# A change to a kernel

A Trainium2 kernel in raw Bass. Each change is traced through the code before it is run; then its result is given, and at the end why.

## The inputs

From the reference program:

~~~python
kernel_name = 'mk_hybrid_d1_jaxref_r4_1c4de5'
~~~

The reference program's inputs, by name, type and shape:

~~~text
L0_attn_a_x: float32 [1, 2048, 512]
L0_attn_a_w_project: float32 [1536, 512]
L0_attn_a_w_out: float32 [512, 512]
L0_attn_b_time_decay: float32 [512]
L0_attn_b_time_first: float32 [512]
L0_attn_b_time_mix_k: float32 [1, 1, 512]
L0_attn_b_time_mix_v: float32 [1, 1, 512]
L0_attn_b_time_mix_r: float32 [1, 1, 512]
L0_attn_b_key_w: float32 [512, 512]
L0_attn_b_value_w: float32 [512, 512]
L0_attn_b_receptance_w: float32 [512, 512]
L0_attn_b_output_w: float32 [512, 512]
L0_ffn_gate_w: float32 [512, 32]
L0_ffn_w_gate: float32 [32, 512, 352]
L0_ffn_w_up: float32 [32, 512, 352]
L0_ffn_w_down: float32 [32, 352, 512]
L0_ffn_sw_gate: float32 [512, 704]
L0_ffn_sw_up: float32 [512, 704]
L0_ffn_sw_down: float32 [704, 512]
~~~

## The kernel

This version passes the check below. Parts that the changes do not touch are left out, as marked.

~~~python
from contextlib import ExitStack
import numpy as np
import concourse.bass as bass
from concourse import mybir
F32 = mybir.dt.float32
F32R = mybir.dt.float32r
BF16 = mybir.dt.bfloat16
I32 = mybir.dt.int32
U32 = mybir.dt.uint32
ALU = mybir.AluOpType
ACT = mybir.ActivationFunctionType
AX = mybir.AxisListType
P = 128
T = 2048
D = 512
KD = D // P
# ... lines 17 to 27 left out
        self.eng, self.sem, self.n = eng, sem, 0
    def step(self, instruction):
        instruction.then_inc(self.sem, 1)
        self.n += 1
    def wait(self):
        self.eng.wait_ge(self.sem, self.n)
    def link(self, instruction):
        self.step(instruction)
        self.wait()
# ... lines 37 to 39 left out
    def sem(self, name):
        self.sems.append(self.nc.alloc_semaphore(name=name))
        return self.sems[-1]
# ... lines 43 to 93 left out
        def sb(name, shape, dt=F32):
            return s.enter_context(nc.sbuf_tensor(name, shape, dt))
# ... lines 96 to 100 left out
        hi = sb("a_hi", [P, NS, BW], F32R)
        lo = sb("a_lo", [P, NS, BW], F32R)
        norm = Norm(k, "a_norm", s)
        p_turn = s.enter_context(nc.psum_tensor("a_p_turn", [P, 2, BW], F32))
# ... lines 105 to 111 left out
        turned = k.sem("a_turned")
# ... lines 113 to 216 left out
def stage_attention(k, ident, values, qk_hi, qk_lo, shift_rows, heads_out):
# ... lines 218 to 237 left out
    with ExitStack() as s:
        def sb(name, shape, dt=F32):
            return s.enter_context(nc.sbuf_tensor(name, shape, dt))
# ... lines 241 to 253 left out
        shift = sb("b_shift", [P, 2, NT])
# ... lines 255 to 260 left out
        p_turn = s.enter_context(nc.psum_tensor("b_p_turn", [P, BW], F32))
# ... lines 262 to 265 left out
        loaded = [k.sem(f"b_stack_loaded{i}") for i in range(2)]
# ... lines 267 to 269 left out
        rows_ready = k.sem("b_rows_ready")
# ... lines 271 to 284 left out
        LOADED = 6 * 16
# ... lines 286 to 293 left out
        with nc.Block() as block:
# ... lines 295 to 422 left out
            def _(pe):
# ... lines 424 to 451 left out
                def products(n, i, m):
# ... lines 453 to 456 left out
                    by, ready = (BY_VECTOR, vector_lo_ready) if m in BY_VECTOR else (BY_POOL, pool_lo_ready)
# ... lines 458 to 493 left out
def stage_attn_out(k, x, wo, ident, heads, resid):
    nc = k.nc
    with ExitStack() as s:
        def sb(name, shape, dt=F32):
            return s.enter_context(nc.sbuf_tensor(name, shape, dt))
        w = sb("c_w", [P, KD, D])
        heads_t = sb("c_heads_t", [P, 2, KD, P])
        p_turn = s.enter_context(nc.psum_tensor("c_p_turn", [P, 2, KD, P], F32))
        p_mm = s.enter_context(nc.psum_tensor("c_p_mm", [P, 2, D], F32))
        x_loaded, w_loaded = k.sem("c_x_loaded"), k.sem("c_w_loaded")
        turned, turned_copied = k.sem("c_turned"), k.sem("c_turned_copied")
# ... lines 505 to 542 left out
E = 32
TOPK = 6
# ... lines 545 to 547 left out
M = 352
SM = 2 * M
FULL = SM // P
# ... lines 551 to 574 stand in the diff
    nc = k.nc
    with ExitStack() as s:
        def sb(what, shape, dt=F32):
            return s.enter_context(nc.sbuf_tensor(f"{name}_{what}", shape, dt))
# ... lines 579 to 585 left out
        NG = 2
        act_gate = sb("act_gate", [P, NG, BW])
        up = sb("up", [P, NG, BW])
        hidden = sb("hidden", [P, 2, FULL + 1, BW])
        down = sb("down", [P, 2, D])
# ... lines 591 to 602 left out
        weight = sb("weight", [P, NT, TOPK])
        chosen = sb("chosen", [P, TOPK, NT, E])
        taken = sb("taken", [P, NT, E])
# ... lines 606 to 612 stand in the diff
        zeros_b = sb("zeros_b", [P, P], BF16)
        base = sb("base", [P, NT, E])
        total = sb("total", [P, E])
        tiles_i = sb("tiles_i", [P, E], I32)
        tiles_f = sb("tiles_f", [P, E])
        ones_e = sb("ones_e", [P, E])
        end = sb("end", [P, E])
        place = sb("place", [P, NT, E])
# ... lines 621 to 624 left out
        tile_of = sb("tile_of", [P, TOPK, NT])
        row_of = sb("row_of", [P, TOPK, NT])
        NR = 3
        row_hot = sb("row_hot", [P, NR, P])
        tile_hot = sb("tile_hot", [P, NR, 2, TILES])
# ... lines 630 to 639 stand in the diff
        p_count = s.enter_context(nc.psum_tensor(f"{name}_p_count", [P, NT, E], F32))
        p_table = s.enter_context(nc.psum_tensor(f"{name}_p_table", [P, 2 * TILES], F32))
        turn_banks = [p_down[:], p_count[:].rearrange("p t e -> p (t e)")]
        def sem(what):
            return k.sem(f"{name}_{what}")
        w_loaded, gate_loaded = sem("w_loaded"), sem("gate_loaded")
        consts, pool_steps, steps = sem("consts"), sem("pool_steps"), sem("vector_steps")
        normed, turned, xT_ready = sem("normed"), sem("turned"), sem("xT_ready")
# ... lines 648 to 654 stand in the diff
        xn_stored, spare_stored = [sem(f"xn_stored{i}") for i in range(2)], sem("spare_stored")
        NF = FULL + 1
# ... lines 657 to 659 left out
        with nc.Block() as block:
            @block.sync
            def _(sp):
                sp.dma_start(wg[:], gate_w).then_inc(gate_loaded, 16)
                sp.dma_start(wup[:], shared_up).then_inc(w_loaded, 16)
                sp.dma_start(wdown[:, 0:FULL, :], shared_down[0:FULL * P, :].rearrange("(c p) d -> p c d", p=P)).then_inc(w_loaded, 16)
                sp.dma_start(wdown[0:TAIL, FULL, :], shared_down[FULL * P:SM, :]).then_inc(w_loaded, 16)
                xn_out, acc_out = rows(xn_rows[0:T, :]), rows(acc_rows[0:T, :])
                sp.wait_ge(consts, N_CONST)
                sp.dma_start(xn_rows[T:ROWS, :], zero_row[:]).then_inc(spare_stored, 16)
# ... lines 670 to 681 left out
            def _(pool):
# ... lines 683 to 685 left out
                pool.memset(zero_row[:], 0.0).then_inc(consts, 1)
                pool.memset(ones_e[:], 1.0).then_inc(consts, 1)
                pool.memset(base[:, 0, :], 0.0).then_inc(consts, 1)
# ... lines 689 to 695 stand in the diff
                pool.affine_select(out=before_b[:], in_=zeros_b[:], compare_op=ALU.is_ge, fill=1.0, base=0,
                                   pattern=[[-1, P]], channel_multiplier=1).then_inc(consts, 1)
                for b in range(NB):
                    for f in range(NF):
# ... lines 700 to 705 left out
                        pool.tensor_tensor(hidden[0:z, b % 2, f, :], act_gate[0:z, n % NG, :], up[0:z, n % NG, :], ALU.mult).then_inc(hidden_ready, 1)
# ... lines 707 to 739 left out
            def _(v):
# ... lines 741 to 792 left out
                v.tensor_copy(place[:], p_count[:]).then_inc(before_read, 1)
                v.wait_ge(total_ready, 1)
                for t in range(1, NT):
                    chain.link(v.tensor_tensor(base[:, t, :], base[:, t - 1, :], p_count[:, t - 1, :], ALU.add))
                chain.link(v.tensor_tensor(total[:], base[:, NT - 1, :], p_count[:, NT - 1, :], ALU.add))
# ... lines 798 to 803 stand in the diff
                chain.link(v.tensor_tensor(place[:], place[:], base[:], ALU.add))
                chain.link(v.tensor_tensor(place[:], place[:], total[:].unsqueeze(1).to_broadcast([P, NT, E]), ALU.add))
                for kk in range(TOPK):
# ... lines 807 to 811 left out
                chain.link(v.scalar_tensor_tensor(row_of[:], tile_of[:], -float(P), slot_f[:], ALU.mult, ALU.add))
                for n, (kk, t) in enumerate(hots):
                    r = n % NR
# ... lines 815 to 822 stand in the diff
                chain.step(v.memset(disp.row_weights[:, TILES:], 0.0))
                chain.link(v.tensor_scalar(unfilled[:], table[:, 0, :], 0.0, spare1[:], ALU.is_equal, ALU.mult))
# ... lines 825 to 849 stand in the diff
                    n = b * NF + f
                    z = size_of(f)
# ... lines 852 to 859 left out
                def shared_block(b):
                    for f in range(NB - 1 if b == 0 else 0, NF):
                        shared_up(b, f)
                    pe.wait_ge(hidden_ready, (b + 1) * NF)
# ... lines 864 to 898 left out
                count = p_count[:].rearrange("p t e -> p (t e)")
                pe.matmul(count, before_b[:], taken_b[:], start=True, stop=True).then_inc(before_ready, 1)
                pe.wait_ge(before_read, 1)
                pe.matmul(count, ones_b[:], taken_b[:], start=True, stop=True).then_inc(total_ready, 1)
                shared_block(1)
                tables(0, len(hots) // 2)
# ... lines 905 to 931 stand in the diff
        p_hid = s.enter_context(nc.psum_tensor(f"{name}_p_hid", [P, MC, P], F32))
# ... lines 933 to 968 stand in the diff
                    pool.tensor_copy(ids_in[:, i:i + 1], disp.row_ids[:, bass.ds(t, 1)]).then_inc(ids_in_ready, 1)
                    pool.wait_ge(ids_in_ready, t + 1)
                    pool.sem_inc(gather_order, 1)
                    pool.indirect_dma_start(out=rows_in[:, i, :], out_offset=None, in_=xn_rows,
                                            in_offset=bass.IndirectOffsetOnAxis(ap=ids_in[:, i:i + 1].bitcast(U32), axis=0)).then_inc(gathered[i], 16)
                def add(t, i):
                    if not (isinstance(t, int) and t == 0):
                        pool.wait_ge(added, t * 16)
# ... lines 977 to 1135 stand in the diff
    K_, V_, R_ = range(3)
    with ExitStack() as s:
        def sb(what, shape, dt=F32):
            return s.enter_context(nc.sbuf_tensor(f"r_{what}", shape, dt))
# ... lines 1140 to 1161 left out
        p_turn = s.enter_context(nc.psum_tensor("r_p_turn", [P, 2, BW], F32))
        p_mm = s.enter_context(nc.psum_tensor("r_p_mm", [P, 4, BW], F32))
        p_out = s.enter_context(nc.psum_tensor("r_p_out", [P, 2, D], F32))
        def sem(what):
            return k.sem(f"r_{what}")
        x_loaded, vec_loaded, w_loaded, wo_loaded = sem("x_loaded"), sem("vec_loaded"), sem("w_loaded"), sem("wo_loaded")
        steps, w_exp, normed, turned, xT_ready = sem("vector_steps"), sem("w_exp"), sem("normed"), sem("turned"), sem("xT_ready")
        scaled, mixed_ready, product, copied = sem("scaled"), sem("mixed_ready"), sem("product"), sem("copied")
        pp_ready, keep_exponent, peak_ready = sem("pp_ready"), sem("keep_exponent"), sem("peak_ready")
        take_exponent, e1_exponent, e2_exponent, ev_ready, weights_ready, e_ready = sem("take_exponent"), sem("e1_exponent"), sem("e2_exponent"), sem("ev_ready"), sem("weights_ready"), sem("e_ready")
        scans_done, fraction_ready, y_ready, pool_steps = sem("scans_done"), sem("fraction_ready"), sem("y_ready"), sem("pool_steps")
# ... lines 1173 to 1177 left out
        with nc.Block() as block:
# ... lines 1179 to 1220 left out
            def _(act):
                def scale_mixes(b, j):
# ... lines 1223 to 1226 left out
                    for c in range(KD):
                        act.activation(mixed[:, n % NMIX, c, :], xT[:, b % 2, c, 1:BW + 1], ACT.Copy,
                                       scale=mix[:, j, c:c + 1]).then_inc(scaled, 1)
# ... lines 1230 to 1411 left out
def on_partitions(w):
    return np.ascontiguousarray(w.reshape(-1, P, w.shape[-1]).transpose(1, 0, 2))
def lay_ffn(inputs):
# ... lines 1415 to 1428 stand in the diff
         ("time_decay", "time_first", "time_mix_k", "time_mix_v", "time_mix_r", "key_w", "value_w", "receptance_w", "output_w")}
    column = lambda v: v.reshape(KD, P).T
    return {
        "mixes": np.ascontiguousarray(np.stack([column(a["time_mix_" + n]) for n in "kvr"], 1)),
        "decay": np.ascontiguousarray(column(a["time_decay"])),
        "first": np.ascontiguousarray(column(a["time_first"])),
# ... lines 1435 to 1443 stand in the diff
        k = Kernel(nc)
        qk_hi, qk_lo = k.dram("qk_hi", [2 * D, T]), k.dram("qk_lo", [2 * D, T])
        shift_rows = k.dram("shift_rows", [2, T])
        ident = ctx.enter_context(nc.sbuf_tensor("ident", [P, P], F32))[:]
        def layer(n, fill):
            xn_rows, acc_rows = k.dram(f"xn_rows{n}", [ROWS, D]), k.dram(f"acc_rows{n}", [ROWS, D])
            with ExitStack() as s:
                disp = Dispatch(k, s, f"disp{n}")
                with ExitStack() as r:
                    resid = r.enter_context(nc.sbuf_tensor(f"resid{n}", [P, NT, D], F32))
# ... lines 1454 to 1460 stand in the diff
            with ExitStack() as s:
                values = s.enter_context(nc.sbuf_tensor("values", [P, NT, D], F32))
                stage_qkv(k, x2, w_project, ident, values, qk_hi, qk_lo)
# ... lines 1464 to 1474 left out
        def load(resid):
            with nc.Block() as block:
                @block.sync
                def _(sp):
                    sp.dma_start(resid[:], rows(time_mixed)).then_inc(resid_loaded, 16)
                    sp.wait_ge(resid_loaded, 16)
# ... lines 1481 to 1487 left out
def kernel(**inputs):
    import concourse.bacc as bacc
    from concourse.bass_utils import run_bass_kernel_spmd
    ffn, rwkv = lay_ffn(inputs), lay_rwkv(inputs)
    x = np.ascontiguousarray(np.asarray(inputs["L0_attn_a_x"]))
    laid_out = {
        "x": x,
# ... lines 1495 to 1501 stand in the diff
    nc = bacc.Bacc("TRN2", target_bir_lowering=False, num_devices=1)
    arrays, args = {}, []
# ... lines 1504 to 1510 left out
~~~

## The check

Each version is built for the chip and then run in the instruction-level simulator with its race detector on. The run must end, and the outputs must be finite and agree with the reference within bounds. A version can fail by a data race, a semaphore race, a deadlock, NaN or inf, wrong values, a read of memory that it has not written, or a refusal by the build. The simulator fills memory that was never written with NaN and refuses most reads of bytes that still belong to an earlier tile.

## Change 1, to the kernel above

~~~diff
--- before.py
+++ after.py
@@ -551,24 +551,29 @@
 TAIL = SM - FULL * P
 MC = -(-M // P)
 MTAIL = M - (MC - 1) * P
-MAX_TILES = (T * TOPK - E) // P + E
-TILES = P
+MIN_TILES = 2
+MAX_TILES = T * TOPK // P + MIN_TILES * E
+TILES = MAX_TILES
 PER_TURN = 6
 MAX_TURNS = -(-(MAX_TILES - 2) // PER_TURN)
-COLUMNS = 2 + MAX_TURNS * PER_TURN + 3
-assert MAX_TILES <= TILES
+AHEAD = 5
+COLUMNS = 2 + MAX_TURNS * PER_TURN + AHEAD + 1
 ROWS = T + P
 UP = KD * 2 * M
 WORDS = UP + MC * D
-SLOTS = 3
+PIECE = WORDS // 2
+RAW = 2
+SPLIT = 3
 class Dispatch:
     def __init__(self, k, scope, name):
         def sb(what, shape, dt):
             return scope.enter_context(k.nc.sbuf_tensor(f"{name}_{what}", shape, dt))
         self.row_ids = sb("row_ids", [P, COLUMNS], I32)
         self.row_weights = sb("row_weights", [P, COLUMNS], F32)
-        self.tile_expert = sb("tile_expert", [1, COLUMNS], I32)
-        self.tile_slot = sb("tile_slot", [1, COLUMNS], I32)
+        self.weights_at = sb("weights_at", [1, COLUMNS], I32)
+        self.piece_from = sb("piece_from", [1, COLUMNS], I32)
+        self.piece_to = sb("piece_to", [1, COLUMNS], I32)
+        self.piece_expert = sb("piece_expert", [1, COLUMNS], I32)
         self.n_turns = sb("n_turns", [1, 1], I32)
         self.release = sb("release", [1, E], I32)
 def stage_router(k, name, ident, resid, gate_w, shared_up, shared_down, xn_rows, acc_rows, disp):
@@ -606,7 +611,7 @@
         taken_b = sb("taken_b", [P, NT * E], BF16)
         iota_e = sb("iota_e", [P, E])
         iota_p = sb("iota_p", [P, P])
-        own_p = sb("own_p", [P, 1])
+        iota_t = sb("iota_t", [P, COLUMNS])
         token1 = sb("token1", [P, NT])
         before_b = sb("before_b", [P, P], BF16)
         ones_b = sb("ones_b", [P, P], BF16)
@@ -630,10 +635,11 @@
         table = sb("table", [P, 2, TILES])
         unfilled = sb("unfilled", [P, TILES])
         spare1 = sb("spare1", [P, 1])
-        ended = sb("ended", [P, E])
-        of_tile = sb("of_tile", [P, 3])
-        third_i = sb("third_i", [P, 1], I32)
-        third_f = sb("third_f", [P, 1])
+        expert_of = sb("expert_of", [1, COLUMNS])
+        begin_of = sb("begin_of", [1, COLUMNS])
+        piece_of = sb("piece_of", [1, COLUMNS])
+        quotient_i = sb("quotient_i", [1, COLUMNS], I32)
+        quotient = sb("quotient", [1, COLUMNS])
         p_mm = s.enter_context(nc.psum_tensor(f"{name}_p_mm", [P, 4, BW], F32))
         p_down = s.enter_context(nc.psum_tensor(f"{name}_p_down", [P, D], F32))
         p_logits = s.enter_context(nc.psum_tensor(f"{name}_p_logits", [P, NT, E], F32))
@@ -648,7 +654,6 @@
         logits_ready, top_ready, exp_ready = sem("logits_ready"), sem("top_ready"), sem("exp_ready")
         taken_ready, before_ready, before_read, total_ready = sem("taken_ready"), sem("before_ready"), sem("before_read"), sem("total_ready")
         hot_ready, hot_used = sem("hot_ready"), sem("hot_used")
-        column_ready, row_ready = sem("column_ready"), sem("row_ready")
         product, gate_act, up_copied, hidden_ready = sem("product"), sem("gate_act"), sem("up_copied"), sem("hidden_ready")
         down_ready, down_copied, acc_ready = sem("down_ready"), sem("down_copied"), sem("acc_ready")
         acc_stored = [sem(f"acc_stored{i}") for i in range(2)]
@@ -689,7 +694,7 @@
                 pool.memset(beaten[:], 0.0).then_inc(consts, 1)
                 pool.iota(iota_e[:], [[1, E]], base=0, channel_multiplier=0, allow_small_or_imprecise_dtypes=True).then_inc(consts, 1)
                 pool.iota(iota_p[:], [[1, P]], base=0, channel_multiplier=0, allow_small_or_imprecise_dtypes=True).then_inc(consts, 1)
-                pool.iota(own_p[:], [[1, 1]], base=0, channel_multiplier=1, allow_small_or_imprecise_dtypes=True).then_inc(consts, 1)
+                pool.iota(iota_t[:], [[1, COLUMNS]], base=0, channel_multiplier=0, allow_small_or_imprecise_dtypes=True).then_inc(consts, 1)
                 pool.iota(spare1[:], [[1, 1]], base=T + 1, channel_multiplier=1, allow_small_or_imprecise_dtypes=True).then_inc(consts, 1)
                 pool.iota(token1[:], [[P, NT]], base=1, channel_multiplier=1, allow_small_or_imprecise_dtypes=True).then_inc(consts, 1)
                 pool.memset(rank[:], 0.0).then_inc(consts, 1)
@@ -798,6 +803,7 @@
                 chain.link(v.tensor_scalar(tiles_i[:], total[:], float(P - 1), None, ALU.add))
                 chain.link(v.tensor_scalar(tiles_i[:], tiles_i[:], 7, None, ALU.arith_shift_right))
                 chain.link(v.tensor_copy(tiles_f[:], tiles_i[:]))
+                chain.link(v.tensor_scalar(tiles_f[:], tiles_f[:], float(MIN_TILES), None, ALU.max))
                 chain.link(v.tensor_tensor_scan(end[:], ones_e[:], tiles_f[:], 0.0, ALU.mult, ALU.add))
                 chain.link(v.tensor_tensor(total[:], end[:], tiles_f[:], ALU.subtract))
                 chain.link(v.tensor_scalar(total[:], total[:], float(P), None, ALU.mult))
@@ -815,8 +821,8 @@
                     if n >= NR:
                         v.wait_ge(hot_used, n - NR + 1)
                     v.tensor_scalar(row_hot[:, r, :], iota_p[:], row_of[:, kk, t:t + 1], None, ALU.is_equal).then_inc(hot_ready, 1)
-                    v.tensor_scalar(tile_hot[:, r, 0, :], iota_p[:], tile_of[:, kk, t:t + 1], token1[:, t:t + 1], ALU.is_equal, ALU.mult).then_inc(hot_ready, 1)
-                    v.tensor_scalar(tile_hot[:, r, 1, :], iota_p[:], tile_of[:, kk, t:t + 1], weight[:, t, kk:kk + 1], ALU.is_equal, ALU.mult).then_inc(hot_ready, 1)
+                    v.tensor_scalar(tile_hot[:, r, 0, :], iota_t[:, 0:TILES], tile_of[:, kk, t:t + 1], token1[:, t:t + 1], ALU.is_equal, ALU.mult).then_inc(hot_ready, 1)
+                    v.tensor_scalar(tile_hot[:, r, 1, :], iota_t[:, 0:TILES], tile_of[:, kk, t:t + 1], weight[:, t, kk:kk + 1], ALU.is_equal, ALU.mult).then_inc(hot_ready, 1)
                 v.wait_ge(hot_used, len(hots))
                 chain.link(v.tensor_copy(table[:].rearrange("p a t -> p (a t)"), p_table[:]))
                 chain.step(v.tensor_copy(disp.row_weights[:, 0:TILES], table[:, 1, :]))
@@ -825,25 +831,43 @@
                 chain.link(v.tensor_tensor(unfilled[:], unfilled[:], table[:, 0, :], ALU.add))
                 chain.step(v.tensor_scalar(disp.row_ids[:, TILES:], spare1[:].to_broadcast([P, COLUMNS - TILES]), -1.0, None, ALU.add))
                 chain.step(v.tensor_scalar(disp.row_ids[:, 0:TILES], unfilled[:], -1.0, None, ALU.add))
-                chain.link(v.tensor_scalar(ended[:], end[:], own_p[:], None, ALU.is_le))
-                chain.link(v.tensor_reduce(of_tile[:, 0:1], ended[:], AX.X, ALU.add))
-                chain.link(v.tensor_scalar(of_tile[:, 0:1], of_tile[:, 0:1], float(E - 1), None, ALU.min))
-                chain.link(v.tensor_scalar(third_i[:], of_tile[:, 0:1], 171.0, None, ALU.mult))
-                chain.link(v.tensor_scalar(third_i[:], third_i[:], 9, None, ALU.arith_shift_right))
-                chain.link(v.tensor_copy(third_f[:], third_i[:]))
-                chain.link(v.scalar_tensor_tensor(of_tile[:, 1:2], third_f[:], -float(SLOTS), of_tile[:, 0:1], ALU.mult, ALU.add))
-                v.tensor_scalar(of_tile[:, 1:2], of_tile[:, 1:2], float(WORDS), None, ALU.mult).then_inc(column_ready, 1)
-                v.wait_ge(row_ready, 1)
-                chain.step(v.tensor_copy(disp.tile_expert[:, 0:TILES], p_table[0:1, 0:TILES]))
-                chain.step(v.tensor_copy(disp.tile_slot[:, 0:TILES], p_table[0:1, TILES:2 * TILES]))
-                chain.step(v.memset(disp.tile_expert[:, TILES:], 0))
-                chain.step(v.memset(disp.tile_slot[:, TILES:], 0))
-                chain.step(v.memset(disp.release[:], 1))
-                chain.wait()
+                compared = chosen[0:1].rearrange("p k t e -> p (k t e)")
+                HALF = -(-COLUMNS // 2)
+                for first in (0, HALF):
+                    n = min(HALF, COLUMNS - first)
+                    ended = compared[:, 0:n * E].rearrange("p (t e) -> p t e", e=E)
+                    ends = end[0:1].unsqueeze(1).to_broadcast([1, n, E])
+                    chain.link(v.tensor_tensor(ended, ends, iota_t[0:1, first:first + n].unsqueeze(2).to_broadcast([1, n, E]), ALU.is_le))
+                    chain.link(v.tensor_reduce(expert_of[:, first:first + n], ended, AX.X, ALU.add))
+                    chain.link(v.tensor_tensor(ended, ended, ends, ALU.mult))
+                    chain.link(v.tensor_reduce(begin_of[:, first:first + n], ended, AX.X, ALU.max))
+                def multiple_of(out, of, modulus, by, add):
+                    scaled, shift = (171.0, 9) if modulus == 3 else (1.0, 1)
+                    chain.link(v.tensor_scalar(quotient_i[:], of, scaled, None, ALU.mult))
+                    chain.link(v.tensor_scalar(quotient_i[:], quotient_i[:], shift, None, ALU.arith_shift_right))
+                    chain.link(v.tensor_copy(quotient[:], quotient_i[:]))
+                    chain.link(v.scalar_tensor_tensor(quotient[:], quotient[:], -float(modulus), of, ALU.mult, ALU.add))
+                    chain.link(v.scalar_tensor_tensor(out[:, 0:COLUMNS - 1], quotient[:, 1:COLUMNS], float(by), add[:, 1:COLUMNS], ALU.mult, ALU.add))
+                chain.link(v.tensor_scalar(expert_of[:], expert_of[:], float(E - 1), None, ALU.min))
+                chain.link(v.tensor_scalar(quotient_i[:], expert_of[:], 171.0, None, ALU.mult))
+                chain.link(v.tensor_scalar(quotient_i[:], quotient_i[:], 9, None, ALU.arith_shift_right))
+                chain.link(v.tensor_copy(quotient[:], quotient_i[:]))
+                chain.link(v.scalar_tensor_tensor(quotient[:], quotient[:], -float(SPLIT), expert_of[:], ALU.mult, ALU.add))
+                chain.link(v.tensor_scalar(disp.weights_at[:], quotient[:], float(WORDS), None, ALU.mult))
+                chain.link(v.tensor_tensor(piece_of[:], iota_t[0:1], begin_of[:], ALU.subtract))
+                chain.link(v.tensor_scalar(piece_of[:], piece_of[:], 1.0, float(PIECE), ALU.min, ALU.mult))
+                chain.link(v.tensor_scalar(expert_of[:], expert_of[:], 1.0, None, ALU.add))
+                for table_row in (disp.piece_from, disp.piece_to, disp.piece_expert):
+                    chain.step(v.memset(table_row[:, COLUMNS - 1:], 0))
+                multiple_of(disp.piece_from, expert_of[:], RAW, WORDS, piece_of)
+                multiple_of(disp.piece_to, expert_of[:], SPLIT, WORDS, piece_of)
+                chain.link(v.tensor_scalar(disp.piece_expert[:, 0:COLUMNS - 1], expert_of[:, 1:COLUMNS], float(E - 1), None, ALU.min))
                 assert PER_TURN == 6 and all(n * 171 >> 10 == n // 6 for n in range(TILES + PER_TURN))
+                assert all(n * 171 >> 9 == n // 3 for n in range(E + 1))
                 chain.link(v.tensor_scalar(disp.n_turns[:], end[0:1, E - 1:E], PER_TURN - 3.0, 171.0, ALU.add, ALU.mult))
                 chain.link(v.tensor_scalar(disp.n_turns[:], disp.n_turns[:], 10, None, ALU.arith_shift_right))
-                chain.link(v.tensor_scalar(disp.release[:, SLOTS:E], end[0:1, 0:E - SLOTS], 1.0, None, ALU.add))
+                chain.step(v.memset(disp.release[:, 0:SPLIT], MIN_TILES))
+                chain.link(v.tensor_scalar(disp.release[:, SPLIT:E], end[0:1, 0:E - SPLIT], float(MIN_TILES), None, ALU.add))
             @block.tensor
             def _(pe):
                 def shared_up(b, f):
@@ -905,27 +929,25 @@
                 shared_block(2)
                 tables(len(hots) // 2, len(hots))
                 shared_block(3)
-                pe.wait_ge(column_ready, 1)
-                for i in range(2):
-                    m = pe.matmul(p_table[0:1, i * TILES:(i + 1) * TILES], of_tile[:, i:i + 1], ident, start=True, stop=True)
-                m.then_inc(row_ready, 1)
-def stage_experts(k, name, ident, up_w, down_w, xn_rows, acc_rows, disp):
+def stage_experts(k, name, ident, weights, xn_rows, acc_rows, disp):
     nc = k.nc
     with ExitStack() as s:
         def sb(what, shape, dt=F32):
             return s.enter_context(nc.sbuf_tensor(f"{name}_{what}", shape, dt))
-        ring = sb("ring", [P, SLOTS * WORDS])
-        rows_in = sb("rows_in", [P, 2, D])
-        rows_t = sb("rows_t", [P, 2, KD, P])
+        NROWS, NY = 6, 3
+        raw = sb("raw", [P, RAW * WORDS])
+        hi = sb("hi", [P, SPLIT * WORDS], F32R)
+        lo = sb("lo", [P, SPLIT * WORDS], F32R)
+        rows_in = sb("rows_in", [P, NROWS, D])
+        rows_hi = sb("rows_hi", [P, 2, KD, P], F32R)
+        rows_lo = sb("rows_lo", [P, 2, KD, P], F32R)
         gate = sb("gate", [P, 2, M])
         hidden = sb("hidden", [P, 2, MC * P])
         hidden_hi = sb("hidden_hi", [P, 2, MC, P], F32R)
         hidden_lo = sb("hidden_lo", [P, 2, MC, P], F32R)
-        down_hi = sb("down_hi", [P, 2, MC, D], F32R)
-        down_lo = sb("down_lo", [P, 2, MC, D], F32R)
-        y = sb("y", [P, 2, D])
-        ids_in = sb("ids_in", [P, 2], I32)
-        ids_out = sb("ids_out", [P, 2], I32)
+        y = sb("y", [P, NY, D])
+        ids_in = sb("ids_in", [P, NROWS], I32)
+        ids_out = sb("ids_out", [P, NY], I32)
         p_turn = s.enter_context(nc.psum_tensor(f"{name}_p_turn", [P, KD, P], F32))
         p_gate = s.enter_context(nc.psum_tensor(f"{name}_p_gate", [P, 2, BW], F32))
         p_up = s.enter_context(nc.psum_tensor(f"{name}_p_up", [P, 2, BW], F32))
@@ -933,36 +955,38 @@
         p_y = s.enter_context(nc.psum_tensor(f"{name}_p_y", [P, 2, D], F32))
         def sem(what):
             return k.sem(f"{name}_{what}")
-        consts, loaded, gathered, turned, rows_ready = sem("consts"), sem("loaded"), [sem(f"gathered{i}") for i in range(2)], sem("turned"), sem("rows_ready")
-        products_ready, gate_ready, hidden_ready, hidden_turned, hidden_copied = sem("products_ready"), sem("gate_ready"), sem("hidden_ready"), sem("hidden_turned"), sem("hidden_copied")
-        hidden_hi_ready, down_hi_ready, down_lo_ready, down_free = sem("hidden_hi_ready"), sem("down_hi_ready"), sem("down_lo_ready"), sem("down_free")
-        down_order = sem("down_order")
+        consts, loaded = sem("consts"), sem("loaded")
+        gathered = [sem(f"gathered{i}") for i in range(NROWS)]
+        turned, rows_hi_ready, rows_lo_ready = sem("turned"), sem("rows_hi_ready"), sem("rows_lo_ready")
+        split_hi_ready, split_done = sem("split_hi_ready"), sem("split_done")
+        products_ready, gate_ready, hidden_ready, hidden_turned = sem("products_ready"), sem("gate_ready"), sem("hidden_ready"), sem("hidden_turned")
+        hidden_hi_ready, hidden_lo_ready = sem("hidden_hi_ready"), sem("hidden_lo_ready")
         tiles_done, y_ready, y_free, added = sem("tiles_done"), sem("y_ready"), sem("y_free"), sem("added")
         ids_in_ready, ids_out_ready = sem("ids_in_ready"), sem("ids_out_ready")
-        slot_free, gather_order, add_order = sem("slot_free"), sem("gather_order"), sem("add_order")
-        LOADED = 3 * 16
+        raw_free, gather_order, add_order, hi_free = sem("raw_free"), sem("gather_order"), sem("add_order"), sem("hi_free")
+        FIRST_PIECES = 3
         def number(eng, ap, most):
             return eng.value_load(ap, min_val=0, max_val=most)
         def turns(eng):
             return number(eng, disp.n_turns[0:1, 0:1], MAX_TURNS)
-        def down_weights(eng, t):
-            at = number(eng, disp.tile_slot[0:1, bass.ds(t, 1)], (SLOTS - 1) * WORDS) + UP
-            whole = (MC - 1) * D
-            return ring[:, bass.ds(at, whole)].rearrange("p (c d) -> p c d", d=D), ring[0:MTAIL, bass.ds(at + whole, D)]
+        def at_tile(eng, table, t, most):
+            return number(eng, table[0:1, bass.ds(t, 1)], most)
+        def in_turn(r, q):
+            return r * PER_TURN + 2 + q
         with nc.Block() as block:
             @block.sync
             def _(sp):
-                with sp.Fori(0, E) as e:
-                    sp.wait_ge(tiles_done, number(sp, disp.release[0:1, bass.ds(e, 1)], TILES))
-                    sp.sem_inc(slot_free, 1)
-                    at = (e % SLOTS) * WORDS
-                    sp.dma_start(ring[:, bass.ds(at, UP)], up_w[bass.ds(e, 1), :, :].rearrange("e p w -> (e p) w")).then_inc(loaded, 16)
-                    sp.dma_start(ring[:, bass.ds(at + UP, (MC - 1) * D)].rearrange("p (c d) -> p c d", d=D),
-                                 down_w[bass.ds(e, 1), 0:(MC - 1) * P, :].rearrange("e (c p) d -> p (e c) d", p=P)).then_inc(loaded, 16)
-                    sp.dma_start(ring[0:MTAIL, bass.ds(at + UP + (MC - 1) * D, D)],
-                                 down_w[bass.ds(e, 1), (MC - 1) * P:M, :].rearrange("e p d -> (e p) d")).then_inc(loaded, 16)
-                    sp.wait_ge(loaded, (e + 1) * LOADED)
-                    sp.sem_inc(slot_free, 1)
+                def load(e, at):
+                    sp.dma_start(raw[:, bass.ds(at, WORDS)], weights[bass.ds(e, 1), :, :].rearrange("e p w -> (e p) w")).then_inc(loaded, 16)
+                for e in range(RAW):
+                    load(e, e * WORDS)
+                    sp.wait_ge(loaded, (e + 1) * 16)
+                with sp.Fori(RAW, E) as e:
+                    sp.wait_ge(split_done, number(sp, disp.release[0:1, bass.ds(e, 1)], TILES + MIN_TILES))
+                    sp.sem_inc(raw_free, 1)
+                    load(e, (e % RAW) * WORDS)
+                    sp.wait_ge(loaded, (e + 1) * 16)
+                    sp.sem_inc(raw_free, 1)
             @block.gpsimd
             def _(pool):
                 def gather(t, i):
@@ -977,159 +1001,177 @@
                         pool.sem_inc(y_free, 1)
                     pool.tensor_copy(ids_out[:, i:i + 1], disp.row_ids[:, bass.ds(t, 1)]).then_inc(ids_out_ready, 1)
                     pool.wait_ge(ids_out_ready, t + 1)
+                    pool.sem_inc(add_order, 1)
                     pool.wait_ge(y_ready, t + 1)
-                    pool.sem_inc(add_order, 1)
                     pool.indirect_dma_start(out=acc_rows, out_offset=bass.IndirectOffsetOnAxis(ap=ids_out[:, i:i + 1].bitcast(U32), axis=0),
                                             in_=y[:, i, :], in_offset=None, compute_op=ALU.add).then_inc(added, 16)
                 n_turns = turns(pool)
                 pool.memset(hidden[:], 0.0).then_inc(consts, 1)
-                pool.sem_inc(y_free, 2)
-                gather(0, 0)
-                gather(1, 1)
+                pool.sem_inc(y_free, NY)
+                for t in range(NROWS):
+                    gather(t, t)
+                add(0, 0)
                 pool.wait_ge(turned, 1)
-                gather(2, 0)
-                pool.wait_ge(turned, 2)
-                gather(3, 1)
-                add(0, 0)
-                pool.wait_ge(turned, 3)
-                gather(4, 0)
+                gather(NROWS, 0)
                 add(1, 1)
                 with pool.Fori(0, MAX_TURNS) as r:
                     with pool.If(r < n_turns):
                         for q in range(PER_TURN):
-                            t, i = r * PER_TURN + 2 + q, q % 2
-                            pool.wait_ge(turned, t + 2)
-                            gather(t + 3, 1 - i)
-                            add(t, i)
-                pool.wait_ge(gathered[0], (n_turns * (PER_TURN // 2) + 3) * 16)
+                            t = in_turn(r, q)
+                            pool.wait_ge(turned, t)
+                            gather(t + AHEAD, (2 + q + AHEAD) % NROWS)
+                            add(t, (2 + q) % NY)
+                pool.wait_ge(gathered[0], (n_turns + 2) * 16)
                 pool.sem_inc(gather_order, 1)
-                pool.wait_ge(gathered[1], (n_turns * (PER_TURN // 2) + 2) * 16)
-                pool.sem_inc(gather_order, 1)
+                for i in range(1, NROWS):
+                    pool.wait_ge(gathered[i], (n_turns + 1) * 16)
+                    pool.sem_inc(gather_order, 1)
                 pool.wait_ge(added, (n_turns * PER_TURN + 2) * 16)
                 pool.sem_inc(add_order, 1)
             @block.scalar
             def _(act):
                 def copy_rows(t, i):
                     act.wait_ge(turned, t + 1)
-                    act.activation(rows_t[:, i, :, :], p_turn[:], ACT.Copy).then_inc(rows_ready, 1)
+                    act.activation(rows_hi[:, i, :, :], p_turn[:], ACT.Copy).then_inc(rows_hi_ready, 1)
                 def silu(t, i):
                     act.wait_ge(products_ready, 2 * t + 1)
                     act.activation(gate[:, i, :], p_gate[:, i, 0:M], ACT.Silu).then_inc(gate_ready, 1)
-                def split_down(t, i):
-                    expert = number(act, disp.tile_expert[0:1, bass.ds(t, 1)], E - 1)
-                    whole, tail = down_weights(act, t)
-                    act.wait_ge(loaded, (expert + 1) * LOADED)
-                    if not (isinstance(t, int) and t == 0):
-                        act.sem_inc(down_free, 1)
-                        act.wait_ge(tiles_done, t)
-                    act.sem_inc(down_free, 1)
-                    act.activation(down_hi[:, i, 0:MC - 1, :], whole, ACT.Copy).then_inc(down_hi_ready, 1)
-                    act.activation(down_hi[0:MTAIL, i, MC - 1, :], tail, ACT.Copy).then_inc(down_hi_ready, 1)
-                def scale_y(t, i):
-                    act.wait_ge(tiles_done, t + 2)
+                def split_next(t):
+                    expert = at_tile(act, disp.piece_expert, t, E - 1)
+                    source = at_tile(act, disp.piece_from, t, RAW * WORDS - PIECE)
+                    place = at_tile(act, disp.piece_to, t, SPLIT * WORDS - PIECE)
+                    act.wait_ge(loaded, (expert + 1) * 16)
+                    act.sem_inc(hi_free, 1)
+                    if not isinstance(t, int):
+                        act.wait_ge(tiles_done, t - 1)
+                        act.sem_inc(hi_free, 1)
+                    act.activation(hi[:, bass.ds(place, PIECE)], raw[:, bass.ds(source, PIECE)], ACT.Copy).then_inc(split_hi_ready, 1)
+                def copy_hidden(t, i):
+                    act.wait_ge(hidden_turned, t + 1)
+                    act.activation(hidden_hi[:, i, :, :], p_hid[:], ACT.Copy).then_inc(hidden_hi_ready, 1)
+                def scale_y(t, i, n):
+                    act.wait_ge(tiles_done, t + 1)
                     act.wait_ge(y_free, t + 1)
-                    act.activation(y[:, i, :], p_y[:, i, :], ACT.Copy, scale=disp.row_weights[:, bass.ds(t, 1)]).then_inc(y_ready, 1)
+                    act.activation(y[:, n, :], p_y[:, i, :], ACT.Copy, scale=disp.row_weights[:, bass.ds(t, 1)]).then_inc(y_ready, 1)
                 n_turns = turns(act)
                 copy_rows(0, 0)
+                act.wait_ge(loaded, 16)
+                for piece in range(2):
+                    act.activation(hi[:, piece * PIECE:(piece + 1) * PIECE], raw[:, piece * PIECE:(piece + 1) * PIECE], ACT.Copy).then_inc(split_hi_ready, 1)
                 copy_rows(1, 1)
-                silu(0, 0)
-                split_down(0, 0)
-                def tile(t, i):
-                    act.wait_ge(products_ready, 2 * t)
-                    copy_rows(t + 1, 1 - i)
-                    silu(t, i)
-                    split_down(t, i)
-                    scale_y(t - 1, 1 - i)
-                tile(1, 1)
+                act.wait_ge(loaded, 32)
+                act.activation(hi[:, WORDS:WORDS + PIECE], raw[:, WORDS:WORDS + PIECE], ACT.Copy).then_inc(split_hi_ready, 1)
+                for t in range(2):
+                    silu(t, t)
+                    split_next(t)
+                    if t >= 1:
+                        scale_y(t - 1, 1 - t, t - 1)
+                    copy_hidden(t, t)
+                    copy_rows(t + 2, t)
                 with act.Fori(0, MAX_TURNS) as r:
                     with act.If(r < n_turns):
                         for q in range(PER_TURN):
-                            t, i = r * PER_TURN + 2 + q, q % 2
-                            tile(t, i)
-                scale_y(n_turns * PER_TURN + 1, 1)
+                            t, i = in_turn(r, q), q % 2
+                            silu(t, i)
+                            split_next(t)
+                            scale_y(t - 1, 1 - i, (1 + q) % NY)
+                            copy_hidden(t, i)
+                            copy_rows(t + 2, i)
+                scale_y(n_turns * PER_TURN + 1, 1, 1)
             @block.vector
             def _(v):
+                def rest_of_rows(t, i):
+                    v.wait_ge(rows_hi_ready, t + 1)
+                    v.tensor_tensor(rows_lo[:, i, :, :], p_turn[:], rows_hi[:, i, :, :].bitcast(F32), ALU.subtract).then_inc(rows_lo_ready, 1)
                 def multiply(t, i):
                     v.wait_ge(gate_ready, t + 1)
                     v.wait_ge(products_ready, 2 * t + 2)
                     v.tensor_tensor(hidden[:, i, 0:M], gate[:, i, :], p_up[:, i, 0:M], ALU.mult).then_inc(hidden_ready, 1)
-                def copy_hidden(t, i):
-                    v.wait_ge(hidden_turned, t + 1)
-                    v.tensor_copy(hidden_hi[:, i, :, :], p_hid[:]).then_inc(hidden_hi_ready, 1)
+                def rest_of_piece(t):
+                    source = at_tile(v, disp.piece_from, t, RAW * WORDS - PIECE)
+                    place = at_tile(v, disp.piece_to, t, SPLIT * WORDS - PIECE)
+                    v.wait_ge(split_hi_ready, FIRST_PIECES + t + 1)
+                    v.tensor_tensor(lo[:, bass.ds(place, PIECE)], raw[:, bass.ds(source, PIECE)], hi[:, bass.ds(place, PIECE)].bitcast(F32),
+                                    ALU.subtract).then_inc(split_done, 1)
+                def rest_of_hidden(t, i):
                     v.wait_ge(hidden_hi_ready, t + 1)
-                    v.tensor_tensor(hidden_lo[:, i, :, :], p_hid[:], hidden_hi[:, i, :, :].bitcast(F32), ALU.subtract).then_inc(hidden_copied, 1)
-                def split_down(t, i):
-                    whole, tail = down_weights(v, t)
-                    v.wait_ge(down_hi_ready, 2 * t + 2)
-                    v.tensor_tensor(down_lo[:, i, 0:MC - 1, :], whole, down_hi[:, i, 0:MC - 1, :].bitcast(F32), ALU.subtract).then_inc(down_lo_ready, 1)
-                    v.tensor_tensor(down_lo[0:MTAIL, i, MC - 1, :], tail, down_hi[0:MTAIL, i, MC - 1, :].bitcast(F32), ALU.subtract).then_inc(down_lo_ready, 1)
+                    v.tensor_tensor(hidden_lo[:, i, :, :], p_hid[:], hidden_hi[:, i, :, :].bitcast(F32), ALU.subtract).then_inc(hidden_lo_ready, 1)
                 n_turns = turns(v)
                 v.wait_ge(consts, 1)
+                rest_of_rows(0, 0)
+                for n, at in enumerate((0, PIECE)):
+                    v.wait_ge(split_hi_ready, n + 1)
+                    v.tensor_tensor(lo[:, at:at + PIECE], raw[:, at:at + PIECE], hi[:, at:at + PIECE].bitcast(F32), ALU.subtract).then_inc(split_done, 1)
+                rest_of_rows(1, 1)
+                v.wait_ge(split_hi_ready, FIRST_PIECES)
+                v.tensor_tensor(lo[:, WORDS:WORDS + PIECE], raw[:, WORDS:WORDS + PIECE], hi[:, WORDS:WORDS + PIECE].bitcast(F32), ALU.subtract).then_inc(split_done, 1)
                 for t in range(2):
                     multiply(t, t)
-                    split_down(t, t)
-                    copy_hidden(t, t)
+                    rest_of_piece(t)
+                    rest_of_hidden(t, t)
+                    rest_of_rows(t + 2, t)
                 with v.Fori(0, MAX_TURNS) as r:
                     with v.If(r < n_turns):
                         for q in range(PER_TURN):
-                            t, i = r * PER_TURN + 2 + q, q % 2
+                            t, i = in_turn(r, q), q % 2
                             multiply(t, i)
-                            split_down(t, i)
-                            copy_hidden(t, i)
+                            rest_of_piece(t)
+                            rest_of_hidden(t, i)
+                            rest_of_rows(t + 2, i)
             @block.tensor
             def _(pe):
-                def turn_rows(t, i, count):
-                    pe.wait_ge(gathered[i], count * 16)
-                    for c in range(KD):
-                        m = pe.transpose(p_turn[:, c, :], rows_in[:, i, c * P:(c + 1) * P], ident)
+                def turn_rows(n, i, count):
+                    pe.wait_ge(gathered[n], count * 16)
+                    for c in range(KD):
+                        m = pe.transpose(p_turn[:, c, :], rows_in[:, n, c * P:(c + 1) * P], ident)
                     m.then_inc(turned, 1)
-                def up(t, i):
-                    expert = number(pe, disp.tile_expert[0:1, bass.ds(t, 1)], E - 1)
-                    at = number(pe, disp.tile_slot[0:1, bass.ds(t, 1)], (SLOTS - 1) * WORDS)
-                    pe.wait_ge(loaded, (expert + 1) * LOADED)
-                    pe.wait_ge(rows_ready, t + 1)
+                def up(t, i, at):
+                    pe.wait_ge(split_done, t + 2)
+                    pe.wait_ge(rows_lo_ready, t + 1)
                     for g, p_g in enumerate((p_gate, p_up)):
-                        for c in range(KD):
-                            m = pe.matmul(p_g[:, i, 0:M], rows_t[:, i, c, :], ring[:, bass.ds(at + (c * 2 + g) * M, M)],
-                                          start=(c == 0), stop=(c == KD - 1))
+                        parts = [(c, x, w) for c in range(KD) for x, w in ((rows_hi, hi), (rows_hi, lo), (rows_lo, hi))]
+                        for n, (c, x, w) in enumerate(parts):
+                            m = pe.matmul(p_g[:, i, 0:M], x[:, i, c, :], w[:, bass.ds(at + (c * 2 + g) * M, M)],
+                                          start=(n == 0), stop=(n == len(parts) - 1))
                         m.then_inc(products_ready, 1)
                 def turn_hidden(t, i):
                     pe.wait_ge(hidden_ready, t + 1)
                     for c in range(MC):
                         m = pe.transpose(p_hid[:, c, :], hidden[:, i, c * P:(c + 1) * P], ident)
                     m.then_inc(hidden_turned, 1)
-                def down(t, i):
-                    pe.wait_ge(hidden_copied, t + 1)
-                    pe.sem_inc(down_order, 1)
-                    pe.wait_ge(down_lo_ready, 2 * t + 2)
-                    parts = [(c, h, w) for c in range(MC) for h, w in ((hidden_hi, down_hi), (hidden_hi, down_lo), (hidden_lo, down_hi))]
-                    for c, h, w in parts:
+                def down(t, i, at):
+                    pe.wait_ge(hidden_lo_ready, t + 1)
+                    parts = [(c, x, w) for c in range(MC) for x, w in ((hidden_hi, hi), (hidden_hi, lo), (hidden_lo, hi))]
+                    for n, (c, x, w) in enumerate(parts):
                         z = P if c < MC - 1 else MTAIL
-                        m = pe.matmul(p_y[:, i, :], h[0:z, i, c, :], w[0:z, i, c, :],
-                                      start=((c, h, w) == parts[0]), stop=((c, h, w) == parts[-1]))
+                        m = pe.matmul(p_y[:, i, :], x[0:z, i, c, :], w[0:z, bass.ds(at + UP + c * D, D)],
+                                      start=(n == 0), stop=(n == len(parts) - 1))
                     m.then_inc(tiles_done, 1)
-                pe.sem_inc(tiles_done, 1)
+                def where(t):
+                    return at_tile(pe, disp.weights_at, t, (SPLIT - 1) * WORDS)
                 n_turns = turns(pe)
                 turn_rows(0, 0, 1)
-                pe.wait_ge(rows_ready, 1)
+                pe.wait_ge(rows_lo_ready, 1)
                 turn_rows(1, 1, 1)
-                up(0, 0)
+                up(0, 0, where(0))
                 turn_hidden(0, 0)
-                pe.wait_ge(rows_ready, 2)
-                turn_rows(2, 0, 2)
-                up(1, 1)
+                pe.wait_ge(rows_lo_ready, 2)
+                turn_rows(2, 0, 1)
+                up(1, 1, where(1))
+                down(0, 0, where(0))
+                turn_hidden(1, 1)
+                pe.wait_ge(rows_lo_ready, 3)
+                turn_rows(3, 1, 1)
                 with pe.Fori(0, MAX_TURNS) as r:
                     with pe.If(r < n_turns):
                         for q in range(PER_TURN):
-                            t, i = r * PER_TURN + 2 + q, q % 2
-                            down(t - 2, i)
-                            turn_hidden(t - 1, 1 - i)
-                            pe.wait_ge(rows_ready, t + 1)
-                            turn_rows(t + 1, 1 - i, r * (PER_TURN // 2) + (3 + q) // 2 + 1)
-                            up(t, i)
-                down(n_turns * PER_TURN, 0)
-                turn_hidden(n_turns * PER_TURN + 1, 1)
-                down(n_turns * PER_TURN + 1, 1)
+                            t, i = in_turn(r, q), q % 2
+                            up(t, i, where(t))
+                            down(t - 1, 1 - i, where(t - 1))
+                            turn_hidden(t, i)
+                            pe.wait_ge(rows_lo_ready, t + 2)
+                            turn_rows((4 + q) % NROWS, i, r + (4 + q) // NROWS + 1)
+                down(n_turns * PER_TURN + 1, 1, where(n_turns * PER_TURN + 1))
 NEG = -1e38
 def stage_rwkv(k, ident, x_rows, mixes, decay, first, w_kvr, w_out, out_rows):
     nc = k.nc
@@ -1415,14 +1457,15 @@
     a = {n: np.asarray(inputs["L0_ffn_" + n]) for n in ("gate_w", "w_gate", "w_up", "w_down", "sw_gate", "sw_up", "sw_down")}
     pair = np.stack([a["w_gate"], a["w_up"]], 2)
     pair = pair.reshape(E, KD, P, 2 * M).transpose(0, 2, 1, 3)
+    down = np.pad(a["w_down"], ((0, 0), (0, MC * P - M), (0, 0)))
+    down = down.reshape(E, MC, P, D).transpose(0, 2, 1, 3).reshape(E, P, MC * D)
     shared = np.stack([a["sw_gate"], a["sw_up"]], 1)
     shared = shared.reshape(KD, P, 2, SM).transpose(1, 0, 2, 3)
     return {
         "gate_w": on_partitions(a["gate_w"]),
         "sup": np.ascontiguousarray(shared),
         "sdown": np.ascontiguousarray(a["sw_down"]),
-        "upw": np.ascontiguousarray(pair.reshape(E, P, UP)),
-        "downw": np.ascontiguousarray(a["w_down"]),
+        "experts": np.ascontiguousarray(np.concatenate([pair.reshape(E, P, UP), down], 2)),
     }
 def lay_rwkv(inputs):
     a = {n: np.asarray(inputs["L0_attn_b_" + n]) for n in
@@ -1435,9 +1478,9 @@
         "wkvr": np.ascontiguousarray(np.stack([on_partitions(a[n].T) for n in ("key_w", "value_w", "receptance_w")], 1)),
         "wout": on_partitions(a["output_w"].T),
     }
-OPERANDS = ["x", "w_project", "w_attn_out", "gate_w", "shared_up", "shared_down", "expert_up", "expert_down",
+OPERANDS = ["x", "w_project", "w_attn_out", "gate_w", "shared_up", "shared_down", "expert_weights",
             "mixes", "decay", "first", "w_kvr", "w_rwkv_out"]
-def build(nc, x, w_project, w_attn_out, gate_w, shared_up, shared_down, expert_up, expert_down,
+def build(nc, x, w_project, w_attn_out, gate_w, shared_up, shared_down, expert_weights,
           mixes, decay, first, w_kvr, w_rwkv_out, out):
     x2, out2 = x.rearrange("b t d -> (b t) d"), out.rearrange("b t d -> (b t) d")
     with ExitStack() as ctx:
@@ -1454,7 +1497,7 @@
                     fill(resid)
                     stage_router(k, f"f{n}", ident, resid, gate_w, shared_up, shared_down, xn_rows, acc_rows, disp)
                     k.end_stage()
-                stage_experts(k, f"g{n}", ident, expert_up, expert_down, xn_rows, acc_rows, disp)
+                stage_experts(k, f"g{n}", ident, expert_weights, xn_rows, acc_rows, disp)
                 k.end_stage()
             return acc_rows[0:T, :]
         def attention(resid):
@@ -1495,7 +1538,7 @@
         "w_project": on_partitions(np.asarray(inputs["L0_attn_a_w_project"]).T),
         "w_attn_out": on_partitions(np.asarray(inputs["L0_attn_a_w_out"]).T),
         "gate_w": ffn["gate_w"], "shared_up": ffn["sup"], "shared_down": ffn["sdown"],
-        "expert_up": ffn["upw"], "expert_down": ffn["downw"],
+        "expert_weights": ffn["experts"],
         "mixes": rwkv["mixes"], "decay": rwkv["decay"], "first": rwkv["first"],
         "w_kvr": rwkv["wkvr"], "w_rwkv_out": rwkv["wout"],
     }
~~~

### Trace

1. The diff, in order.
   - Constants: MIN_TILES=2, MAX_TILES=96+64=160, TILES=160, MAX_TURNS=ceil(158/6)=27, AHEAD=5, COLUMNS=2+162+6=170. UP=4·704=2816, MC=3, WORDS=2816+1536=4352, PIECE=2176, RAW=2, SPLIT=3.
   - Dispatch: four tables replace tile_expert and tile_slot.
   - Router: iota_t replaces own_p, `tile_hot` compares with iota_t, tile counts are floored at 2, piece tables are built on Vector, and the two table matmuls and their semaphores go.
   - Experts: raw/hi/lo buffers, six gather slots, three y slots, all engine loops rewritten.
   - Host: one `experts` array for all experts, with down padded to 384 rows.

2. Table sizes. `p_table` is [P, 2·160] F32, 1280 bytes, inside one 2 KiB bank. `tile_hot` is [P,3,2,160]; the matmul free size 320 is under 512. Const count: iota_t replaces own_p one for one, so N_CONST is unchanged.

3. Scratch reuse. `chosen[0:1]` holds 6·16·32=3072 elements. HALF=85, 85·32=2720, so it fits. Its earlier readers run before `hot_used` completes; the writes are on Vector itself. Lines 807 to 811, which derive slots from `chosen`, are left out, but they precede linked `row_of`, which needs their results. `iota_t[0:1, first:first+n]` reaches 170, its exact width.

4. Expert table. `end` is the inclusive scan. For column t, expert_of counts ends ≤ t, begin_of is the largest end ≤ t. With first expert 2 tiles: t=0 gives expert 0, begin 0; t=2 gives expert 1, begin 2. piece_of=min(t−begin,1)·2176. For padding columns past the last end, expert_of becomes 32 then min 31, begin is the total end, so piece_of is still 0 or 2176. `weights_at` is (e mod 3)·4352, computed as e−3·(171e>>9), sound to 32. The tile total is at most 32·2 + 96 = 160 in the float bound: each max(2, ceil(c/128)) ≤ 2 + c/128. Good.

5. Piece tables. expert_of becomes e+1 (1..32). `multiple_of(piece_from, …, 2)` gives ((e(t+1)+1) mod 2)·WORDS + piece(t+1) at column t. In modulus 2 the scale is 1.0, shift 1. Largest source is 4352+2176=6528, and the stated bound RAW·WORDS−PIECE=8704−2176=6528. Place at most 8704+2176=10880=13056−2176. At column COLUMNS−1 the memset supplies 0. piece_expert(t)=min(e(t+1)+1,31). So at tile t, piece (t+1) of the next expert is split. Tile 0 splits expert 1 piece 1; tile 1 (with next column t=2 starting expert 1) splits expert 2 piece 0. The startup splits expert 0 pieces 0 and 1 and expert 1 piece 0. FIRST_PIECES=3 agrees.

6. Later tiles of a long expert. Third tile: t−begin=2, min 1, so piece 1 is split again. Does this rewrite hi words being read? During tile t the target is slot (e+1) mod 3, while tile t reads e mod 3 and tile t−1 reads e or e−1. Every expert has at least 2 tiles. The guard `act.wait_ge(tiles_done, t - 1)` means tiles 0..t−2 finished. At tile t, t+1 has expert e(t+1); writes hit slot e(t+1)+1. Last reader of that slot is expert e(t+1)−2. If t+1 begins expert e, the expert e−2 ended at or before t−2, since e−1 holds at least t−1 and t. Tiles up to t−2 done: covered.
   Repeated split of piece 1 while `up` reads that slot? The slot's expert starts at the next begin. Its reader waits `split_done ≥ t+2`.

7. Check that count. split_done before loop: 3 start-ups, then one per tile. `up(t)` needs all pieces of e(t). Last piece-1 split for e(t) happens at tile ≤ begin−2, increment number 3+begin−2+1=begin+2 ≤ t+2. For t=2 as begin of expert 1, the split at tile 0 is increment 4. Satisfied. For t=0: wait 2, pieces 0 and 1. Act's second hi write against Vector's earlier read of hi: Act waits tiles_done ≥ t−1; tile t−2's `down` follows `up(t−2)`, whose wait covers split_done ≥ t only, i.e. splits through tile t−3. Is the split at tile t−1 by Vector, reading hi at the same place, ordered before Act's rewrite at tile t?

8. Act at tile t first runs `silu(t)`, waiting `products_ready ≥ 2t+1`, hence `up(t)` ran past `split_done ≥ t+2`, i.e. tiles through t−2. Tile t−1's split is increment t+3. However, `copy_hidden(t-1)` then `copy_rows(t+1)` precede on Act. copy_rows(t+1) waits turned t+2, which is turn_rows(t+1) after `rows_lo_ready ≥ t+1`, i.e. rest_of_rows(t). On Vector rest_of_rows(t) comes at tile t−2 (`rest_of_rows(t+2)`). `up(t)` needs rows_lo_ready ≥ t+1, the same item, issued at tile t−2. So silu(t) implies only Vector's tile t−2 work.
   Other path: `turned`≥t+2 needs no more. `down(t-1)` needs hidden_lo_ready t, which Vector issues at tile t−1 after rest_of_piece(t−1), but silu(t) needs only `up(t)`, which is before `down(t-1)`. So Vector's read at tile t−1 is not ordered before Act's write at tile t by these.

9. Does the same place recur at t−1 and t? At tile t−1 the split is piece(t), at t piece(t+1), same when t−begin ≥ 1 and both columns lie in one expert: an expert of three tiles has columns begin+1 and begin+2 both piece 1. With T·TOPK=12288 assignments over 32 experts, mean 384 rows, so at least three tiles is normal. Is Vector's `tensor_tensor` reading hi[place] at tile t−1 against Act's write hi[place] at tile t?
   Act between them: split_next(t−1), scale_y(t−2), copy_hidden(t−1), copy_rows(t+1), silu(t). copy_hidden(t−1) waits `hidden_turned ≥ t`, from turn_hidden(t−1), which waits `hidden_ready ≥ t`: Vector's multiply(t−1), which precedes rest_of_piece(t−1). No order yet. Then copy_rows(t+1) waits turned ≥ t+2. PE at tile t−1 iteration: up(t−1), down(t−2), turn_hidden(t−1), wait rows_lo_ready ≥ t+1, turn_rows(t+1).

10. Correction to step 8: with t'=t−1 in the loop `pe.wait_ge(rows_lo_ready, t' + 2)` is t+1, namely rest_of_rows(t), called as `rest_of_rows(t'+2)` at tile t−2. So Vector's work at t−1 is still not included.
    Then the wait inside split_next(t): `tiles_done ≥ t−1` means down(t−2) done, needing hidden_lo_ready ≥ t−1, Vector tile t−2. scale_y is after. So no wait seen by Act covers Vector's rest_of_piece(t−1), unless via `loaded`: `loaded ≥ (piece_expert+1)·16`. Loads of expert e wait split_done ≥ release[e], unchanged between repeated pieces of one expert.

11. Does raw add any order? Raw slot load for e waits release[e]=end[e−3]+2 splits. Expert e−2's last split is at tile end[e−3]−2 for a first piece 1, increment end[e−3]+2; later repeats read expert e−2's raw slot from tiles after that. Column t+1 in expert f splits f+1. Repeats continue until column end[f]−1, tile end[f]−2, increment end[f]+2. With f=e−3, expert e−2 is split last at end[e−3]+2. Consistent; raw is closed by `sp.wait_ge(split_done, …)`.

12. The other ring checks. Rows: gather(t+5) after turned ≥ t, slot of tile t−1, transposed. y: three slots; add(t) waits added t·16, y_free 3+t, scale_y(t) waits y_free t+1, i.e. add t−2 ≥ DMA t−3 landed; closed. p_turn: rest_of_rows(t) before turn_rows(t+1), closed. p_hid: turn_hidden(t) follows down(t−1), which waits `hidden_lo_ready`; closed. SBUF in experts: raw 34816, hi and lo 52224 each, rows 12288, rows_hi/lo 8192, gate 2816, hidden 3072, hidden_hi/lo 6144, y 6144 bytes: 177,920, plus ids, dispatch about 4 KiB and ident; under 208 KiB.

13. Forecast. The unpaired access is hi at `place`: Vector's read in rest_of_piece(t−1) against Act's rewrite in split_next(t), for experts of three or more tiles. Bytes written are identical, so values would not change, and a detector based on ordering would report a data race. The other rings of steps 11 and 12 met a closing line. The Act write is reachable without Vector's tile t−1 read being finished, so a data race is the likely first failure.

Verdict before the run: it fails with a data race (chance of passing: 23 in 100).

### Result

The version failed with a data race.

~~~text
RaceCondition: Single-core race (core 0)
WRITE(g1_hi) without proper synchronization with prior op READ(g1_hi) which is DVE instruction #1546, but this WRITE is only synchronized with DVE instructions through #1545.
Prior Instruction I-6831 : DVE TensorTensor out=[dt.float32r@g1_lo_set:R[DVE_tmp_6840][[13056, 128], [1, 2176]]] in=[dt.float32@g1_raw_set:R[DVE_tmp_6834][[8704, 128], [1, 2176]], dt.float32@g1_hi_set:R[DVE_tmp_6838][[13056, 128], [1, 2176]]] op=AluOpType.subtract  update:S[g1_split_done]++1
Current Instruction I-6329 : ACT Activation out=[dt.float32r@g1_hi_set:R[Activation_tmp_6327][[13056, 128], [1, 2176]]] in=[dt.float32@g1_raw_set:R[Activation_tmp_6323][[8704, 128], [1, 2176]], 0, 1, 0] func=ActivationFunctionType.Copy  update:S[g1_split_hi_ready]++1
~~~

## Trying a fix

Step 10 found it: DVE #1546 is `rest_of_piece(t-1)`, reading `g1_hi`; #1545 is `multiply(t-1)`, the last Vector work that reaches I-6329, `split_next(t)`. That write needs `split_done` at `FIRST_PIECES + t`, at fixed tile 1 too.

~~~diff
--- before.py
+++ after.py
@@ -1046,4 +1046,6 @@
                         act.wait_ge(tiles_done, t - 1)
                         act.sem_inc(hi_free, 1)
+                    act.wait_ge(split_done, FIRST_PIECES + t)
+                    act.sem_inc(hi_free, 1)
                     act.activation(hi[:, bass.ds(place, PIECE)], raw[:, bass.ds(source, PIECE)], ACT.Copy).then_inc(split_hi_ready, 1)
                 def copy_hidden(t, i):
~~~

Before tile t Vector has counted three start-up pieces and t later ones, so the wait covers its last read of `hi`. No cycle follows: `rest_of_piece(t-1)` needs only Act's and TensorE's work that precedes `split_next(t)`. Vector alone raises `split_done`, in order, so no semaphore race is added. A later fault hidden by the stop, in values or in the second expert stage, remains the main risk, but the printed rings close. Chance of passing: 83 in 100.

The patched version passed the check.

The run confirms that the pair is now ordered and that nothing else stops the check; it was not run on a chip. The patch cures the fault by a true order. It gives up the overlap of Act's `hi` copy with Vector's previous subtract, also where the two places differ. At tile 0 the wait protects no repeated place. At tile 1 it does so where expert 0 has three tiles or more. The code shows no other place to mend.

## Why change 1 failed

The deciding rule, from the message, is that a write must be ordered after an earlier read.

Before the change, `down_hi` alternated between two slots. With one early count, Act's `tiles_done >= t` covered `down(t - 2)`, whose wait on `down_lo_ready` covered Vector's last read of that slot.

On a chip (not run) the repeated write carries equal bytes. The overview page of the Trainium skill calls unsynchronised access a real hazard, yet here the values stay.

The trace in hindsight. Right, and by the real cause: step 9, with step 10, found the repeated piece and the missing order, and step 13 named the pair.

Step 7 is false: "covers split_done ≥ t only, i.e. splits through tile t−3". Tile n's split is increment n+4, so t means through tile t−4.

Step 8 is false: "silu(t) implies only Vector's tile t−2 work". It also implies `multiply(t - 1)`, as step 9 shows. Its "needs no more" for `turned` fails in the same way: on TensorE `turn_rows` for tile t+1 follows `turn_hidden(t - 1)`, which waits for `multiply(t - 1)`. Step 10 repeats it: "Vector's work at t−1 is still not included"; `multiply(t - 1)` is included, `rest_of_piece(t - 1)` is not. Step 10 also misnames a call: with t' = t−1, the call that Vector makes at tile t−2 is `rest_of_rows(t'+1)`, not `rest_of_rows(t'+2)`.

Step 11 is false in "later repeats read expert e−2's raw slot from tiles after that": tile end[e−3]−2 is the last repeat, as the step's own later count shows. Step 6's "the target is slot (e+1) mod 3, while tile t reads e mod 3" fails where tile t+1 begins a new expert; the sentences after it cover that case.

Step 3's scratch reuse leans on left-out lines. The patched version keeps all the rest of change 1 and passes, so the check finds no further fault in the code that steps 2 to 12 looked at. No second fault was named.

To carry over. Where a loop may write a place again, check that each write is ordered, by its own wait or through other waits, after every earlier read of that place by another engine. A split that repeats its last piece is such a rewrite, and the check asks for the order even if the bytes are equal. A wait on the consumer's tile count may stop just short of that read.
